# A change to a kernel

A Trainium2 kernel in raw Bass. Each change is traced through the code before it is run; then its result is given, and at the end why.

## The inputs

The reference program's inputs, by name, type and shape:

~~~text
L0_attn_x: float32 [1, 2048, 128]
L0_attn_phazor_init_re: float32 [128]
L0_attn_phazor_init_im: float32 [128]
L0_attn_phazor_angle: float32 [128]
L0_attn_ln_minus_ln_phazor_abs: float32 [128]
L0_attn_last_conv_re: float32 [128]
L0_attn_last_conv_im: float32 [128]
L0_attn_ln_phazor_scale: float32 [128]
L0_ffn_W_r: float32 [128, 128]
L0_ffn_W_k: float32 [128, 128]
L0_ffn_W_v: float32 [128, 128]
L0_ffn_mu_r: float32 [128]
L0_ffn_mu_k: float32 [128]
L1_attn_norm_g: float32 [128]
L1_attn_norm_b: float32 [128]
L1_attn_f_Win: float32 [512, 128]
L1_attn_f_convw: float32 [256, 1, 4]
L1_attn_f_convb: float32 [256]
L1_attn_f_Wx: float32 [40, 256]
L1_attn_f_Wdt: float32 [256, 8]
L1_attn_f_bdt: float32 [256]
L1_attn_f_Alog: float32 [256, 16]
L1_attn_f_D: float32 [256]
L1_attn_f_Wout: float32 [128, 256]
L1_attn_b_Win: float32 [512, 128]
L1_attn_b_convw: float32 [256, 1, 4]
L1_attn_b_convb: float32 [256]
L1_attn_b_Wx: float32 [40, 256]
L1_attn_b_Wdt: float32 [256, 8]
L1_attn_b_bdt: float32 [256]
L1_attn_b_Alog: float32 [256, 16]
L1_attn_b_D: float32 [256]
L1_attn_b_Wout: float32 [128, 256]
L1_ffn_ln1_g: float32 [128]
L1_ffn_ln1_b: float32 [128]
L1_ffn_ln2_g: float32 [128]
L1_ffn_ln2_b: float32 [128]
L1_ffn_wq: float32 [128, 128]
L1_ffn_bq: float32 [128]
L1_ffn_wk: float32 [128, 128]
L1_ffn_bk: float32 [128]
L1_ffn_wv: float32 [128, 128]
L1_ffn_bv: float32 [128]
L1_ffn_wo: float32 [128, 128]
L1_ffn_bo: float32 [128]
L1_ffn_gate_w: float32 [128, 8]
L1_ffn_gate_b: float32 [8]
L1_ffn_w1: float32 [8, 128, 512]
L1_ffn_b1: float32 [8, 512]
L1_ffn_w2: float32 [8, 512, 128]
L1_ffn_b2: float32 [8, 128]
~~~

## The kernel

This version passes the check below. Parts that the changes do not touch are left out, as marked.

~~~python
from contextlib import ExitStack
import numpy as np
import concourse.bass as bass
from concourse import mybir
F32 = mybir.dt.float32
BF16 = mybir.dt.bfloat16
I32 = mybir.dt.int32
ALU = mybir.AluOpType
ACT = mybir.ActivationFunctionType
AX = mybir.AxisListType
P = 128
T = 2048
NT = T // P
CH = 512
NCH = T // CH
TPC = CH // P
# ... lines 17 to 20 left out
NH, HD = 16, 8
NE, NF = 8, 512
NFB = NF // P
DI, NS, KC, DR = 256, 16, 4, 8
NB = DI // P
# ... lines 26 to 33 left out
class Shared:
# ... lines 35 to 38 left out
    def end_stage(self, nc):
        nc.clear_and_free_semaphores(self.sems)
        nc.all_engine_barrier()
        self.sems = []
def natural(dram):
    return dram.rearrange("o (i p) d -> p (o i) d", p=P)
def layer0_stage(nc, S, dr):
    with ExitStack() as ctx:
        def sb(name, shape, dt=F32):
            return ctx.enter_context(nc.sbuf_tensor(name, shape, dt))
        def sem(name):
            return S.enter_sem(nc, name)
        X = sb("l0_x", [P, NT, P])
# ... lines 52 to 78 left out
        ident_w = S.ident
        banks = S.banks
        x_in = [sem(f"l0_x_in{q}") for q in range(4)]
        vec_in, w_in = sem("l0_vec_in"), sem("l0_w_in")
        pool_c, dve_c, act_c = sem("l0_pool_chain"), sem("l0_dve_chain"), sem("l0_act_chain")
# ... lines 84 to 94 left out
        block = ctx.enter_context(nc.Block())
# ... lines 96 to 98 left out
        def _(sp):
            sp.dma_start(S.vec[:, :], dr["vecs"]).then_inc(vec_in, 16)
            for q in range(4):
                sp.dma_start(X[:, 4 * q:4 * q + 4, :], natural(dr["x"])[:, 4 * q:4 * q + 4, :]).then_inc(x_in[q], 16)
# ... lines 103 to 105 left out
        def _(pool):
            pool.iota(ti[:, :], pattern=[[1, T]], base=0, channel_multiplier=0).then_inc(tok_ready, 1)
            pool.memset(S.ident[:, :], 0.0).then_inc(pool_c, 1)
            pool.memset(S.flip[:, :], 0.0).then_inc(pool_c, 1)
            pool.memset(xpad[:, 0:1], 0.0).then_inc(pool_c, 1)
            pool.wait_ge(pool_c, 3)
            pool.affine_select(out=S.ident[:, :], in_=S.ident[:, :], compare_op=ALU.not_equal, fill=1.0,
                               base=0, pattern=[[-1, P]], channel_multiplier=1).then_inc(ident_ready, 1)
            pool.affine_select(out=S.flip[:, :], in_=S.flip[:, :], compare_op=ALU.not_equal, fill=1.0,
                               base=-(P - 1), pattern=[[1, P]], channel_multiplier=1).then_inc(ident_ready, 1)
# ... lines 116 to 122 left out
        def _(act):
            act.wait_ge(vec_in, 16)
            act.activation(decay, V("lnml"), ACT.Exp).then_inc(decay_ready, 1)
            act.wait_ge(decs_ready, 1)
            act.activation(r_abs, dec_s, ACT.Exp, scale=-1.0).then_inc(rabs_ready, 1)
            act.wait_ge(var_ready, 1)
            act.activation(lnv[:, :], w2v[:, :], ACT.Ln).then_inc(act_c, 1)
            act.wait_ge(act_c, 1)
            act.activation(rstd[:, :], lnv[:, :], ACT.Exp, scale=-0.5).then_inc(rstd_ready, 1)
# ... lines 132 to 135 left out
            act.activation(sinT[:, :], turns[:, :], ACT.Sin, scale=SIN_SCALE).then_inc(trig_ready, 1)
            act.wait_ge(turn_ready, 2)
            act.activation(cosT[:, :], whole[:, :], ACT.Sin, scale=SIN_SCALE).then_inc(trig_ready, 1)
# ... lines 139 to 144 left out
            act.activation(lnv[:, :], w2v[:, :], ACT.Ln).then_inc(act_c, 1)
            act.wait_ge(act_c, 2)
            act.activation(rstd[:, :], lnv[:, :], ACT.Exp, scale=-0.5).then_inc(rstd1_ready, 1)
            act.wait_ge(w2_ready, 1)
            act.activation(lnv[:, :], w2v[:, :], ACT.Ln).then_inc(act_c, 1)
            act.wait_ge(act_c, 3)
            act.activation(rstd2[:, :], lnv[:, :], ACT.Exp, scale=-0.5).then_inc(rstd2_ready, 1)
            for c in range(NCH):
                act.wait_ge(xh_psum, 2 * c + 1)
                act.activation(S.xh[:, 0, c * CH:(c + 1) * CH], banks[c][:, :], ACT.Copy).then_inc(act_c, 1)
                act.wait_ge(xh_psum, 2 * c + 2)
                act.activation(S.xh[:, 1, T - (c + 1) * CH:T - c * CH], banks[4 + c][:, :], ACT.Copy).then_inc(act_c, 1)
        @block.vector
        def _(dve):
            count = [0]
            def link(ins):
                count[0] += 1
                ins.then_inc(dve_c, 1)
                dve.wait_ge(dve_c, count[0])
# ... lines 164 to 167 left out
            for q in range(4):
                dve.wait_ge(x_in[q], 16)
                for i in range(4 * q, 4 * q + 4):
                    last = dve.bn_stats(st6[:, i, :], X[:, i, :])
            link(last)
            for i in range(NT):
                last = dve.bn_aggr(mv[:, i, :], st6[:, i, :])
            link(last)
            dve.tensor_scalar(w2v[:, :], mv[:, :, 1], EPS, None, ALU.add).then_inc(var_ready, 1)
            dve.wait_ge(rstd_ready, 1)
            for i in range(NT):
                dve.tensor_scalar(XN[:, i, :], X[:, i, :], mv[:, i, 0:1], rstd[:, i:i + 1],
# ... lines 180 to 183 left out
            link(dve.tensor_scalar(whole[:, :], turns[:, :], ROUND, -ROUND, ALU.add, ALU.add))
            link(dve.tensor_tensor(turns[:, :], turns[:, :], whole[:, :], ALU.subtract))
            link(dve.tensor_scalar(p_re[:, :], turns[:, :], 0.25, None, ALU.add))
            link(dve.tensor_scalar(p_im[:, :], p_re[:, :], ROUND, -ROUND, ALU.add, ALU.add))
            dve.sem_inc(turn_ready, 1)
            link(dve.tensor_tensor(whole[:, :], p_re[:, :], p_im[:, :], ALU.subtract))
            dve.sem_inc(turn_ready, 1)
            dve.wait_ge(rabs_ready, 1)
            link(dve.tensor_scalar(gate, r_abs, -1.0, 1.0, ALU.mult, ALU.add))
# ... lines 193 to 202 left out
            link(dve.scalar_tensor_tensor(out=in_im, in0=l_im, scalar=cosT[:, 1:2], in1=tmp3,
                                          op0=ALU.mult, op1=ALU.add))
            dve.tensor_scalar(p_re[:, :], cosT[:, :], a_re, None, ALU.mult)
            link(dve.tensor_scalar(p_im[:, :], cosT[:, :], a_im, None, ALU.mult))
            dve.scalar_tensor_tensor(out=p_re[:, :], in0=sinT[:, :], scalar=a_im, in1=p_re[:, :],
                                     op0=ALU.mult, op1=ALU.add)
            dve.wait_ge(xT_ready, NCH)
            link(dve.tensor_scalar(tmp1, a_re, -1.0, None, ALU.mult))
            link(dve.scalar_tensor_tensor(out=p_im[:, :], in0=sinT[:, :], scalar=tmp1, in1=p_im[:, :],
                                          op0=ALU.mult, op1=ALU.add))
# ... lines 213 to 215 left out
            dve.scalar_tensor_tensor(out=xr[:, :], in0=dx[:, :], scalar=V("mu_r"), in1=x_prev,
                                     op0=ALU.mult, op1=ALU.add).then_inc(mixin_ready, 1)
            dve.scalar_tensor_tensor(out=xk[:, :], in0=dx[:, :], scalar=V("mu_k"), in1=x_prev,
                                     op0=ALU.mult, op1=ALU.add).then_inc(mixin_ready, 1)
            dve.tensor_tensor_scan(turns[:, :], r_abs.to_broadcast([P, T]), p_re[:, :], in_re, ALU.mult, ALU.add)
            link(dve.tensor_tensor_scan(whole[:, :], r_abs.to_broadcast([P, T]), p_im[:, :], in_im,
                                        ALU.mult, ALU.add))
# ... lines 223 to 225 left out
            for c in range(NCH):
                sl = slice(c * CH, (c + 1) * CH)
# ... lines 228 to 231 left out
                dve.tensor_tensor(s_mix[:, sl], s_mix[:, sl], xr[:, sl], ALU.add).then_inc(mix_ready, 1)
            for c in range(NCH):
                dve.wait_ge(back_done, c + 1)
                link(dve.tensor_tensor(X[:, TPC * c:TPC * (c + 1), :], X[:, TPC * c:TPC * (c + 1), :],
                                       banks[c][:, :].rearrange("p (i d) -> p i d", d=P), ALU.add))
                for i in range(TPC * c, TPC * (c + 1)):
                    last = dve.bn_stats(st6[:, i, :], X[:, i, :])
            link(last)
            for i in range(NT):
                last = dve.bn_aggr(mv[:, i, :], st6[:, i, :])
            link(last)
            dve.tensor_scalar(w2v[:, :], mv[:, :, 1], EPS, None, ALU.add).then_inc(var1_ready, 1)
            dve.wait_ge(rstd1_ready, 1)
            for i in range(NT):
                last = dve.tensor_scalar(S.xn1[:, i, :], X[:, i, :], mv[:, i, 0:1], rstd[:, i:i + 1],
# ... lines 247 to 249 left out
            link(dve.tensor_scalar(w2v[:, :], w2v[:, :], EPS, None, ALU.add))
            dve.sem_inc(w2_ready, 1)
            link(dve.tensor_tensor(S.res[:, :, :], X[:, :, :], S.xn1[:, :, :], ALU.add))
# ... lines 253 to 300 left out
NG = 4
HG = NH // NG
DQ = 9 * HD
DM = DQ + 3
VW = 32
def attention_prep_stage(nc, S, dr):
    with ExitStack() as ctx:
        def sb(name, shape, dt=F32):
            return ctx.enter_context(nc.sbuf_tensor(name, shape, dt))
        def sem(name):
            return S.enter_sem(nc, name)
        W = sb("ap_w", [P, 3, P])
        bv = sb("ap_bv", [P, P])
# ... lines 314 to 316 left out
        banks = S.banks
        w_in, dve_c = sem("ap_w_in"), sem("ap_dve_chain")
        ones_ready, ones_in = sem("ap_ones_ready"), sem("ap_ones_in")
        hn_ready, qk_psum, v_psum = sem("ap_hn"), sem("ap_qk_psum"), sem("ap_v_psum")
        f_ready, hi_ready, v_ready = sem("ap_f"), sem("ap_hi"), sem("ap_v")
        rem1_ready, parts_ready = sem("ap_rem1"), sem("ap_parts_ready")
        stored = [sem("ap_stored_q"), sem("ap_stored_k")]
        block = ctx.enter_context(nc.Block())
# ... lines 325 to 327 left out
        def _(sp):
            for i, n in enumerate(("wq", "wk", "wv")):
                sp.dma_start(W[:, i, :], dr[n]).then_inc(w_in, 16)
            sp.dma_start(bv[:, :], dr["bv"]).then_inc(w_in, 16)
            sp.wait_ge(ones_ready, 1)
            for g in range(NG):
                sp.dma_start(S.ks[DQ:DM, HG * g * T:HG * (g + 1) * T].rearrange("r (h t) -> r h t", t=T),
                             S.ones[0:3, :].unsqueeze(1).to_broadcast([3, HG, T])).then_inc(ones_in, 16)
# ... lines 336 to 339 left out
            sp.wait_ge(ones_in, 16 * NG)
# ... lines 341 to 351 left out
                    act.activation(rem[:, c * CH:(c + 1) * CH], banks[4 * w + c][:, :], ACT.Identity,
                                   bias=V(bias)).then_inc(f_ready, 1)
                act.wait_ge(f_ready, NCH * (w + 1))
                act.activation(parts[:, 0, :], rem[:, :], ACT.Copy).then_inc(hi_ready, 1)
        @block.vector
        def _(dve):
            count = [0]
            def link(ins):
                count[0] += 1
                ins.then_inc(dve_c, 1)
                dve.wait_ge(dve_c, count[0])
            link(dve.tensor_copy(S.identb[:, :], S.ident[:, :]))
            dve.tensor_scalar(hn[:, :], S.xh[:, 0, :], V("ln1_g"), V("ln1_b"), ALU.mult, ALU.add).then_inc(hn_ready, 1)
            for w in range(2):
                dve.wait_ge(hi_ready, w + 1)
                link(dve.tensor_tensor(rem[:, :], rem[:, :], parts[:, 0, :], ALU.subtract))
                link(dve.tensor_copy(parts[:, 1, :], rem[:, :]))
                dve.tensor_tensor(parts[:, 2, :], rem[:, :], parts[:, 1, :], ALU.subtract).then_inc(parts_ready, 1)
# ... lines 370 to 378 stand in the diff
            pe.wait_ge(hn_ready, 1)
            for w in range(2):
                for c in range(NCH):
                    pe.matmul(banks[4 * w + c][:, :], W[:, w, :], hn[:, c * CH:(c + 1) * CH],
                              start=True, stop=True).then_inc(qk_psum, 1)
            pe.wait_ge(f_ready, NCH)
            for c in range(NCH):
                for i in range(TPC):
                    t = TPC * c + i
                    mm = pe.matmul(banks[c][:, P * i:P * (i + 1)], hn[:, P * t:P * (t + 1)], W[:, 2, :],
                                   start=True, stop=True)
                mm.then_inc(v_psum, 1)
def attention_stage(nc, S, dr):
    with ExitStack() as ctx:
        def sb(name, shape, dt=F32):
            return ctx.enter_context(nc.sbuf_tensor(name, shape, dt))
        def sem(name):
            return S.enter_sem(nc, name)
# ... lines 397 to 428 stand in the diff
                        sp.dma_start(S.qs[rows, h * T:(h + 1) * T],
                                     S.qk_dram[0][i:i + 1, HD * h:HD * (h + 1), :].to_broadcast([3, HD, T]))\
# ... lines 431 to 448 stand in the diff
            pool.wait_ge(pool_c, 1)
            pool.memset(vg[:, :, :, HD:HD + 1], 1.0).then_inc(pool_c, 1)
# ... lines 451 to 546 stand in the diff
                pe.wait_ge(probs_ready, s * (2 * NT) + (2 * kt + 4))
                for j in range(HG):
                    mm = pe.matmul(o_bank[VW * j:VW * (j + 1), :], vg[:, kt, j, :],
                                   probs[:, kt % 2, j // 2, CH * (j % 2):CH * (j % 2 + 1)],
# ... lines 551 to 591 stand in the diff
            return ctx.enter_context(nc.sbuf_tensor(name, shape, dt))
        def sem(name):
            return S.enter_sem(nc, name)
# ... lines 595 to 602 stand in the diff
        def _(sp):
            sp.dma_start(W[:, :], dr["wo"]).then_inc(w_in, 16)
            sp.dma_start(bo[:, :], dr["bo"]).then_inc(w_in, 16)
            sp.wait_ge(w_in, 32)
        @block.scalar
        def _(act):
            for c in range(NCH):
                act.wait_ge(oT_psum, c + 1)
                act.activation(oT[:, c * CH:(c + 1) * CH], banks[c][:, :], ACT.Copy).then_inc(oT_ready, 1)
# ... lines 612 to 619 stand in the diff
                pe.wait_ge(oT_ready, c + 1)
                for i in range(TPC):
                    t = TPC * c + i
                    mm = pe.matmul(banks[4 + c][:, P * i:P * (i + 1)], oT[:, P * t:P * (t + 1)], W[:, :],
                                   start=True, stop=True)
# ... lines 625 to 630 stand in the diff
                r = S.res[:, TPC * c:TPC * (c + 1), :]
                dve.wait_ge(proj_done, c + 1)
                dve.tensor_tensor(x2, x2, banks[4 + c][:, :].rearrange("p (i d) -> p i d", d=P), ALU.add).then_inc(dve_c, 1)
                dve.wait_ge(dve_c, 3 * c + 1)
                dve.tensor_tensor(x2, x2, bo[:, :].unsqueeze(1).to_broadcast([P, TPC, P]), ALU.add).then_inc(dve_c, 1)
                dve.wait_ge(dve_c, 3 * c + 2)
                dve.tensor_tensor(r, r, x2, ALU.add).then_inc(dve_c, 1)
# ... lines 638 to 644 stand in the diff
            S.ks = big.enter_context(nc.sbuf_tensor("at_ks", [P, NH * T], BF16))
            with ExitStack() as c2:
# ... lines 647 to 656 stand in the diff
BC3 = 3 * BC
def mamba_prep_stage(nc, S, dr, d):
    name = "fb"[d]
    with ExitStack() as ctx:
        def sb(n, shape, dt=F32):
            return ctx.enter_context(nc.sbuf_tensor(f"mp{name}_{n}", shape, dt))
        def sem(n):
            return S.enter_sem(nc, f"mp{name}_{n}")
        w_in_sb = sb("w_in", [P, 2 * DI])
        w_x = sb("w_x", [P, NB, BC3 + DR])
        w_dt = sb("w_dt", [P, DI])
        xm = sb("xm", [P, T])
        up = sb("up", [P, NB, T + KC - 1])
        rem = xm
        soft = up
        mid = sb("mid", [P, T], BF16)
        dtr = sb("dtr", [P, T])
        banks, lo4, hi4 = S.banks, S.psum[:, 0:T], S.psum[:, T:2 * T]
        w_load = sem("w_load")
        pad_ready, xm_ready, dve_c, act_c, pool_c = sem("pad"), sem("xm_r"), sem("dve_chain"), sem("act_chain"), sem("pool_chain")
        u_psum, u_out, z_psum, z_out = sem("u_psum"), sem("u_out"), sem("z_psum"), sem("z_out")
        conv_ready, u_ready = sem("conv"), sem("u_ready")
        xd_psum, hi_ready, dtr_ready, split_done = sem("xd_psum"), sem("hi"), sem("dtr_r"), sem("split")
        dt_psum, relu_ready, soft_ready, aexp_ready = sem("dt_psum"), sem("relu"), sem("soft"), sem("aexp")
        exp_ready = sem("exp_ready")
        block = ctx.enter_context(nc.Block())
# ... lines 683 to 691 left out
        def _(pool):
            pool.memset(up[:, :, 0:KC - 1], 0.0).then_inc(pad_ready, 1)
            if d == 0:
                pool.memset(S.sel[:, :], 0.0).then_inc(pool_c, 1)
                sel = S.sel[:, :].rearrange("k (j m) -> k j m", m=P)
                for r in range(3):
                    pool.wait_ge(pool_c, r + 1)
                    pool.affine_select(out=sel, in_=sel, compare_op=ALU.not_equal, fill=1.0, base=-BC * r,
                                       pattern=[[-1, BC], [0, P]], channel_multiplier=1).then_inc(pool_c, 1)
        @block.scalar
        def _(act):
# ... lines 703 to 716 left out
            act.activation(S.aneg[:, :], S.vec[:, a0:a0 + NB * NS], ACT.Exp).then_inc(aexp_ready, 1)
            for b in range(NB):
                act.wait_ge(dt_psum, b + 1)
                sf = soft[:, b, 0:T]
                act.activation(sf, (hi4, lo4)[b], ACT.Abs, bias=V(f"{name}_bdt{b}")).then_inc(act_c, 1)
            for b in range(NB):
                sf = soft[:, b, 0:T]
                act.wait_ge(act_c, b + 1)
                act.activation(sf, sf, ACT.Exp, scale=-1.0).then_inc(exp_ready, 1)
# ... lines 726 to 730 left out
        def _(dve):
            count = [0]
            def link(ins):
                count[0] += 1
                ins.then_inc(dve_c, 1)
                dve.wait_ge(dve_c, count[0])
            dve.tensor_scalar(xm[:, :], S.xh[:, d, :], V("norm_g"), V("norm_b"), ALU.mult, ALU.add).then_inc(xm_ready, 1)
            for b in range(NB):
                link(dve.tensor_scalar(S.diag[:, b, :], S.ident[:, :], V(f"{name}_D{b}"), None, ALU.mult))
            dve.wait_ge(pad_ready, 1)
            for b in range(NB):
                dve.wait_ge(u_out, b + 1)
                acc = S.dt[:, b, :]
                link(dve.tensor_scalar(acc, up[:, b, 0:T], V(f"{name}_convw{b}0"), V(f"{name}_convb{b}"),
                                       ALU.mult, ALU.add))
                for k in range(1, KC):
                    ins = dve.scalar_tensor_tensor(out=acc, in0=up[:, b, k:k + T], scalar=V(f"{name}_convw{b}{k}"),
                                                   in1=acc, op0=ALU.mult, op1=ALU.add)
# ... lines 749 to 760 left out
            for b in range(NB):
                dve.wait_ge(act_c, b + 1)
                dve.tensor_scalar(S.dt[:, b, :], (hi4, lo4)[b], V(f"{name}_bdt{b}"), 0.0, ALU.add,
                                  ALU.max).then_inc(relu_ready, 1)
            for b in range(NB):
                dve.wait_ge(relu_ready, b + 1)
                dve.wait_ge(soft_ready, b + 1)
                link(dve.tensor_tensor(S.dt[:, b, :], S.dt[:, b, :], soft[:, b, 0:T], ALU.add))
                link(dve.tensor_tensor(S.dtu[:, b, :], S.dt[:, b, :], S.u[:, b, :], ALU.mult))
        @block.tensor
        def _(pe):
            pe.wait_ge(w_load, 48)
            pe.wait_ge(xm_ready, 1)
            for which, done, free in ((0, u_psum, None), (1, z_psum, u_out)):
                for b in range(NB):
# ... lines 776 to 781 left out
                    mm.then_inc(done, 1)
# ... lines 783 to 798 left out
def mamba_scan_stage(nc, S, dr, d):
    name = "fb"[d]
    with ExitStack() as ctx:
        def sb(n, shape, dt=F32):
            return ctx.enter_context(nc.sbuf_tensor(f"ms{name}_{n}", shape, dt))
        def sem(n):
            return S.enter_sem(nc, f"ms{name}_{n}")
# ... lines 806 to 814 left out
        block = ctx.enter_context(nc.Block())
        @block.scalar
        def _(act):
            act.sem_inc(c_copied, 2)
            with act.Fori(0, NCH) as c:
                for n in range(NS):
                    act.wait_ge(scanned, c * (NB * NS) + NB * (n + 1))
                    act.sem_inc(turns, 1)
                    for b in range(NB):
                        act.activation(decay[:, n % 2, b, :], S.dt[:, b, bass.ds(c * CH, CH)], ACT.Exp,
                                       scale=S.aneg[:, NS * b + n:NS * b + n + 1]).then_inc(decay_ready, 1)
# ... lines 826 to 829 left out
        def _(dve):
            dve.sem_inc(scanned, 2 * NB)
            dve.sem_inc(b_free, 2 * NB)
            dve.sem_inc(y_free, NB)
            dve.wait_ge(first_ready, 1)
            with dve.Fori(0, NCH) as c:
                for n in range(NS):
                    dve.wait_ge(b_spread, c * NS + (n + 1))
                    dve.wait_ge(scanned, c * (NB * NS) + NB * (n + 1))
                    for b in range(NB):
                        dve.tensor_tensor(inject[:, n % 2, b, :], S.dtu[:, b, bass.ds(c * CH, CH)], b_bank[n % 2],
                                          ALU.mult).then_inc(b_free, 1)
                    for b in range(NB):
                        step = NB * n + b
                        dve.wait_ge(decay_ready, c * (NB * NS) + (step + 1))
                        dve.wait_ge(b_free, c * (NB * NS) + (step + 1 + 2 * NB))
                        dve.wait_ge(weighted, c * (NB * NS) + (step + 1 + 2 * NB))
                        dve.tensor_tensor_scan(S.h[:, b, n, :], decay[:, n % 2, b, :], inject[:, n % 2, b, :],
                                               S.h[:, b, n, CH - 1:CH], ALU.mult, ALU.add).then_inc(scanned, 1)
                dve.wait_ge(summed, c * NS + (NS + 2))
                for b in range(NB):
                    gated = S.zs[:, b, bass.ds(c * CH, CH)]
                    dve.tensor_tensor(gated, gated, y_bank[b], ALU.mult).then_inc(y_free, 1)
        @block.gpsimd
        def _(pool):
            pool.sem_inc(weighted, WC)
            pool.memset(S.h[:, :, :, CH - 1:CH], 0.0).then_inc(first_ready, 1)
            with pool.Fori(0, NCH) as c:
# ... lines 858 to 865 left out
        def _(pe):
            pe.sem_inc(summed, 2)
            def spread(c, n):
                cols = bass.ds(c * CH, CH)
# ... lines 870 to 875 left out
            with pe.Fori(0, NCH) as c:
                spread(c, 0)
                spread(c, 1)
                for b in range(NB):
                    pe.wait_ge(y_free, c * NB + (b + 1))
                    pe.matmul(y_bank[b], S.diag[:, b, :], S.u[:, b, bass.ds(c * CH, CH)],
                              start=True, stop=False)
                for n in range(NS):
                    for b in range(NB):
                        pe.wait_ge(weighted, c * (NB * NS) + (NB * n + b + 1 + WC))
                        mm = pe.matmul(y_bank[b], S.ident[:, :], hc[:, n % 2, b, :],
# ... lines 887 to 890 left out
def mamba_out_stage(nc, S, dr, d):
    name = "fb"[d]
    with ExitStack() as ctx:
        def sem(n):
            return S.enter_sem(nc, f"mo{name}_{n}")
        w_out = ctx.enter_context(nc.sbuf_tensor(f"mo{name}_w", [P, NB, P], F32))
        nat = ctx.enter_context(nc.sbuf_tensor(f"mo{name}_nat", [P, NCH, CH], F32))
        w_load, out_psum, nat_ready, turned, added = sem("w_load"), sem("psum"), sem("nat_ready"), sem("turned"), sem("added")
        banks = S.banks
        block = ctx.enter_context(nc.Block())
# ... lines 901 to 905 left out
        def _(pe):
# ... lines 907 to 914 left out
            if d:
                for c in range(NCH):
                    pe.wait_ge(nat_ready, c + 1)
                    pe.matmul(banks[4 + c], S.flip[:, :], nat[:, c, :], start=True, stop=True).then_inc(turned, 1)
        @block.scalar
        def _(act):
            if d:
                for c in range(NCH):
                    act.wait_ge(out_psum, c + 1)
                    act.activation(nat[:, c, :], banks[c], ACT.Copy).then_inc(nat_ready, 1)
        @block.vector
        def _(dve):
            for c in range(NCH):
                if d == 0:
                    dve.wait_ge(out_psum, c + 1)
                    r = S.res[:, TPC * c:TPC * (c + 1), :]
                    dve.tensor_tensor(r, r, banks[c].rearrange("p (i d) -> p i d", d=P), ALU.add).then_inc(added, 1)
                else:
                    dve.wait_ge(turned, c + 1)
                    for i in range(TPC):
                        r = S.res[:, NT - 1 - (TPC * c + i), :]
                        dve.tensor_tensor(r, r, banks[4 + c][:, P * i:P * (i + 1)], ALU.add).then_inc(added, 1)
def mamba(nc, S, dr):
    with ExitStack() as ctx:
        def sb(n, shape, dt=F32):
            return ctx.enter_context(nc.sbuf_tensor(f"m_{n}", shape, dt))
        S.u, S.zs, S.dt, S.dtu = (sb(n, [P, NB, T]) for n in ("u", "zs", "dt", "dtu"))
        S.bc = sb("bc", [BC3, T], BF16)
        S.sel = sb("sel", [BC3, BC * P], BF16)
        S.aneg = sb("aneg", [P, NB * NS])
        S.diag = sb("diag", [P, NB, P])
        for d in range(2):
            mamba_prep_stage(nc, S, dr, d)
            S.end_stage(nc)
            with ExitStack() as c2:
                S.h = c2.enter_context(nc.sbuf_tensor(f"m_h{d}", [P, NB, NS, CH], F32))
                mamba_scan_stage(nc, S, dr, d)
                S.end_stage(nc)
            mamba_out_stage(nc, S, dr, d)
            S.end_stage(nc)
def moe_prep_stage(nc, S, dr):
    with ExitStack() as ctx:
        def sb(n, shape, dt=F32):
            return ctx.enter_context(nc.sbuf_tensor(f"xp_{n}", shape, dt))
        def sem(n):
            return S.enter_sem(nc, f"xp_{n}")
# ... lines 961 to 967 left out
        banks = S.banks
        w_load, rank_ready, dve_c, act_c = sem("w_load"), sem("rank"), sem("dve_chain"), sem("act_chain")
        var_ready, rstd_ready, xn_ready, xn_psum, hn_ready = sem("var"), sem("rstd"), sem("xn_r"), sem("xn_psum"), sem("hn_r")
        lg_psum, oh_ready, ohT_psum, ohT_ready, b2_psum = sem("lg_psum"), sem("oh_r"), sem("ohT_psum"), sem("ohT_r"), sem("b2_psum")
        block = ctx.enter_context(nc.Block())
# ... lines 973 to 981 left out
        def _(pool):
            pool.iota(rank_i[:, :], pattern=[[-1, NE]], base=NE, channel_multiplier=0).then_inc(rank_ready, 1)
        @block.scalar
        def _(act):
            act.wait_ge(var_ready, 1)
            act.activation(lnv[:, :], lnv[:, :], ACT.Ln).then_inc(act_c, 1)
            act.wait_ge(act_c, 1)
            act.activation(rstd[:, :], lnv[:, :], ACT.Exp, scale=-0.5).then_inc(rstd_ready, 1)
            for c in range(NCH):
                act.wait_ge(xn_psum, c + 1)
                act.activation(S.hn2[:, c * CH:(c + 1) * CH], banks[c], ACT.Identity, bias=V("ln2_b"),
                               scale=V("ln2_g")).then_inc(hn_ready, 1)
# ... lines 994 to 997 left out
        def _(dve):
            count = [0]
            def link(ins):
                count[0] += 1
                ins.then_inc(dve_c, 1)
                dve.wait_ge(dve_c, count[0])
            for i in range(NT):
                last = dve.bn_stats(st6[:, i, :], S.xn1[:, i, :])
            link(last)
            for i in range(NT):
                last = dve.bn_aggr(mv[:, i, :], st6[:, i, :])
            link(last)
            dve.tensor_scalar(lnv[:, :], mv[:, :, 1], EPS, None, ALU.add).then_inc(var_ready, 1)
# ... lines 1011 to 1018 left out
            link(dve.tensor_tensor(lg[:, :, :], banks[4][:, 0:NT * NE].rearrange("p (i e) -> p i e", e=NE),
                                   gb[:, :].unsqueeze(1).to_broadcast([P, NT, NE]), ALU.add))
# ... lines 1021 to 1028 left out
            for c in range(NCH):
                dve.wait_ge(b2_psum, c + 1)
                r = S.res[:, TPC * c:TPC * (c + 1), :]
                dve.tensor_tensor(r, r, banks[4 + c].rearrange("p (i d) -> p i d", d=P), ALU.add).then_inc(dve_c, 1)
# ... lines 1033 to 1057 left out
def moe_stage(nc, S, dr):
    with ExitStack() as ctx:
        def sb(n, shape, dt=F32):
            return ctx.enter_context(nc.sbuf_tensor(f"xe_{n}", shape, dt))
        def sem(n):
            return S.enter_sem(nc, f"xe_{n}")
        w1, w2, b1 = sb("w1", [P, 2, NF]), sb("w2", [P, 2, NFB, P]), sb("b1", [P, 2, NFB])
        mid = sb("mid", [P, 2, NFB, CH])
        banks = S.banks
# ... lines 1067 to 1071 left out
        def _(sp):
            def load(e, par):
                sp.dma_start(w1[:, par, :], dr["w1"][bass.ds(e, 1)].rearrange("o h f -> h (o f)")).then_inc(w_load[par], 16)
                sp.dma_start(w2[:, par, :, :], dr["w2"][bass.ds(e, 1)].rearrange("o (b p) h -> p (o b) h", p=P))\
                    .then_inc(w_load[par], 16)
                sp.dma_start(b1[:, par, :], dr["b1"][bass.ds(e, 1)].rearrange("o p b -> p (o b)")).then_inc(w_load[par], 16)
# ... lines 1078 to 1084 left out
        def _(act):
            with act.Fori(0, NP) as ep:
                for par in range(2):
                    for c in range(NCH):
                        step = NCH * par + c
                        act.wait_ge(y_psum, ep * (2 * NCH) + (step + 1))
                        for f in range(NFB):
                            act.wait_ge(mid_psum, ep * (2 * NCH * NFB) + (NFB * step + f + 1))
# ... lines 1093 to 1095 left out
        def _(dve):
            dve.sem_inc(added, 2)
            with dve.Fori(0, NP) as ep:
                for par in range(2):
                    for c in range(NCH):
                        step = NCH * par + c
                        dve.wait_ge(y_psum, ep * (2 * NCH) + (step + 3))
# ... lines 1103 to 1109 left out
                        dve.wait_ge(added, ep * (2 * NCH) + (step + 3))
        @block.tensor
        def _(pe):
            pe.sem_inc(mid_ready, NFB)
            pe.sem_inc(y_psum, 2)
            def hidden(ep, par, c):
                step = NCH * par + c
                for f in range(NFB):
                    pe.wait_ge(mid_ready, ep * (2 * NCH * NFB) + (NFB * step + f + 1))
                    pe.matmul(banks[f], w1[:, par, P * f:P * (f + 1)], S.hn2[:, c * CH:(c + 1) * CH],
                              start=True, stop=True).then_inc(mid_psum, 1)
            def output(ep, par, c):
                step = NCH * par + c
                pe.wait_ge(added, ep * (2 * NCH) + (step + 1))
                pe.wait_ge(mid_ready, ep * (2 * NCH * NFB) + (NFB * (step + 2)))
# ... lines 1125 to 1140 left out
        S.hn2 = ctx.enter_context(nc.sbuf_tensor("x_hn2", [P, T], F32))
        S.oh = ctx.enter_context(nc.sbuf_tensor("x_oh", [P, NT, NE], F32))
# ... lines 1143 to 1146 left out
def build(nc, dr, out, upto=9):
    with ExitStack() as ctx:
        S = Shared()
        S.sems = []
        S.ident = ctx.enter_context(nc.sbuf_tensor("ident", [P, P], F32))
        S.flip = ctx.enter_context(nc.sbuf_tensor("flip", [P, P], F32))
        S.vec = ctx.enter_context(nc.sbuf_tensor("vec", [P, NV], F32))
        S.res = ctx.enter_context(nc.sbuf_tensor("res", [P, NT, P], F32))
        S.xn1 = ctx.enter_context(nc.sbuf_tensor("xn1", [P, NT, P], F32))
        S.xh = ctx.enter_context(nc.sbuf_tensor("xh", [P, 2, T], F32))
        psum = ctx.enter_context(nc.psum_tensor("psum", [P, 8 * CH], F32))
        S.psum = psum
        S.banks = [psum[:, i * CH:(i + 1) * CH] for i in range(8)]
        S.sc01, S.sc23 = psum[:, 0:2 * CH], psum[:, 2 * CH:4 * CH]
# ... lines 1161 to 1207 left out
def kernel(**inputs):
# ... lines 1209 to 1212 left out
    dr = {k: nc.dram_tensor(f"in_{k}", v.shape, mybir.dt.from_np(v.dtype), kind="ExternalInput").ap()
# ... lines 1214 to 1218 left out
~~~

## The check

Each version is built for the chip and then run in the instruction-level simulator with its race detector on. The run must end, and the outputs must be finite and agree with the reference within bounds. A version can fail by a data race, a semaphore race, a deadlock, NaN or inf, wrong values, a read of memory that it has not written, or a refusal by the build. The simulator fills memory that was never written with NaN and refuses most reads of bytes that still belong to an earlier tile.

## Change 1, to the kernel above

~~~diff
--- before.py
+++ after.py
@@ -370,9 +370,10 @@
             dve.wait_ge(w_in, 64)
             for c in range(NCH):
                 dve.wait_ge(v_psum, c + 1)
-                dve.tensor_tensor(S.v[:, TPC * c:TPC * (c + 1), :],
-                                  banks[c][:, :].rearrange("p (i d) -> p i d", d=P),
-                                  bv[:, :].unsqueeze(1).to_broadcast([P, TPC, P]), ALU.add).then_inc(v_ready, 1)
+                for i in range(TPC):
+                    dve.tensor_tensor(S.v[:, :, TPC * c + i, :],
+                                      banks[c][:, P * i:P * (i + 1)].rearrange("p (g d) -> p g d", g=NG),
+                                      bv[:, :].rearrange("p (g d) -> p g d", g=NG), ALU.add).then_inc(v_ready, 1)
         @block.tensor
         def _(pe):
             pe.wait_ge(w_in, 64)
@@ -397,32 +398,41 @@
         vg = sb("at_vg", [P, NT, HG, VW])
         probs = sb("at_probs", [P, 2, 2, 2 * CH])
         osb = sb("at_osb", [P, CH])
-        mpart = sb("at_mpart", [P, HG * NT, NCH])
-        mx = sb("at_mx", [P, HG * NT])
-        mrem = sb("at_mrem", [P, HG * NT])
-        m3 = sb("at_m3", [P, 3, HG * NT], BF16)
-        MR = 3 * HG * NT // 2
-        mrow = sb("at_mrow", [MR, 2, P], BF16)
+        ROWS = HG * TPC
+        NMAX = ROWS * NCH
+        PER = 5
+        LAST = -(-NMAX // PER)
+        mpart = sb("at_mpart", [P, ROWS, NCH])
+        mx = sb("at_mx", [P, ROWS])
+        mrem = sb("at_mrem", [P, ROWS])
+        m3 = sb("at_m3", [P, 3, ROWS], BF16)
+        mrow = sb("at_mrow", [3 * ROWS, P], BF16)
         rden = sb("at_rden", [P, TPC, HG])
         s_banks = [[S.banks[0], S.banks[1]], [S.banks[2], S.banks[3]]]
         s_pair = S.sc01, S.sc23
         o_bank, t_bank, m_bank = S.banks[4], S.banks[5], [S.banks[6], S.banks[7]]
-        t_bf = t_bank[:, :].bitcast(BF16)
+        t_bf = t_bank.bitcast(BF16)
         q_in = [sem(f"at_q_in{g}") for g in range(NG)]
         k_in = [sem(f"at_k_in{g}") for g in range(NG)]
         mrow_in = sem("at_mrow_in")
-        dve_c, act_c, pool_c = sem("at_dve_chain"), sem("at_act_chain"), sem("at_pool_chain")
+        dve_c, pool_c, sp_c, pe_c = (sem(f"at_{n}_chain") for n in ("dve", "pool", "sp", "pe"))
         max_scores, max_free = sem("at_max_scores"), sem("at_max_free")
         m3_ready, mT_psum, mrow_ready = sem("at_m3"), sem("at_mT"), sem("at_mrow_ready")
-        scores, scores_free = sem("at_scores"), sem("at_scores_free")
+        scores = sem("at_scores")
         probs_ready, probs_free = sem("at_probs_ready"), sem("at_probs_free")
         vg_ready = sem("at_vg_ready")
         o_copied, o_turned, o_normed = sem("at_o_copied"), sem("at_o_turned"), sem("at_o_normed")
         block = ctx.enter_context(nc.Block())
         HT = HG * T
+        NSTEP = NG * NCH
+        assert NCH == 4
+        def group_of(s):
+            return (s >> 2) & 3
+        def chunk_of(s):
+            return s & 3
         @block.sync
         def _(sp):
-            for g in range(NG):
+            def load(g):
                 for h in range(HG * g, HG * (g + 1)):
                     for i in range(3):
                         rows = slice(3 * HD * i, 3 * HD * (i + 1))
@@ -431,18 +441,21 @@
                             .then_inc(q_in[g], 16)
                         sp.dma_start(S.ks[rows, h * T:(h + 1) * T],
                                      S.qk_dram[1][:, HD * h:HD * (h + 1), :]).then_inc(k_in[g], 16)
-            def place_max(g, done):
-                sp.wait_ge(mrow_ready, done)
+            def place_max(s):
+                sp.wait_ge(mrow_ready, s + 1)
+                sp.sem_inc(sp_c, 1)
                 for r in range(3):
                     for j in range(HG):
-                        k = r * HG + j
-                        half, at = divmod(k * NT, MR)
-                        sp.dma_start(S.qs[DQ + r:DQ + r + 1, bass.ds(g * HT + j * T, T)].rearrange("o (i p) -> o i p", p=P),
-                                     mrow[at:at + NT, half, :]).then_inc(mrow_in, 16)
-            place_max(0, 1)
-            with sp.Fori(0, NG - 1) as g:
-                place_max(g + 1, g + 2)
-            sp.wait_ge(mrow_in, 16 * 3 * HG * NG)
+                        sp.dma_start(S.qs[DQ + r:DQ + r + 1, bass.ds(group_of(s) * HT + chunk_of(s) * CH + j * T, CH)]
+                                     .rearrange("o (i p) -> o i p", p=P),
+                                     mrow[ROWS * r + TPC * j:ROWS * r + TPC * (j + 1), :]).then_inc(mrow_in, 16)
+            load(0)
+            place_max(0)
+            for g in range(1, NG):
+                load(g)
+            with sp.Fori(1, NSTEP) as s:
+                place_max(s)
+            sp.wait_ge(mrow_in, 16 * 3 * HG * NSTEP)
         @block.gpsimd
         def _(pool):
             pool.memset(vg[:, :, :, :], 0.0).then_inc(pool_c, 1)
@@ -451,96 +464,107 @@
             pool.wait_ge(pool_c, 2)
             with pool.Fori(0, NG) as g:
                 pool.wait_ge(probs_free, g * (NCH * NT) + 2)
+                pool.sem_inc(pool_c, 1)
                 pool.tensor_copy(vg[:, :, :, 0:HD],
-                                 S.v[:, :, bass.ds(g * (HG * HD), HG * HD)].rearrange("p i (j d) -> p i j d", d=HD))\
+                                 S.v[:, bass.ds(g, 1), :, :].rearrange("p o i (j d) -> p (o i) j d", d=HD))\
                     .then_inc(vg_ready, 1)
         @block.scalar
         def _(act):
-            with act.Fori(0, NG) as g:
-                with act.Fori(0, NCH) as qc:
-                    s = g * NCH + qc
-                    for kt in range(NT):
-                        act.wait_ge(probs_free, s * NT + (kt + 1))
-                        for p in range(2):
-                            act.wait_ge(scores, s * (2 * NT) + (2 * kt + p + 1))
-                            act.activation(probs[:, kt % 2, p, :], s_pair[p][:, :], ACT.Exp,
-                                           scale=float(HD) ** -0.5).then_inc(probs_ready, 1)
+            with act.Fori(0, NSTEP) as s:
+                for kt in range(NT):
+                    act.wait_ge(probs_free, s * NT + (kt + 1))
+                    for p in range(2):
+                        act.wait_ge(scores, s * (2 * NT) + (2 * kt + p + 1))
+                        act.activation(probs[:, kt % 2, p, :], s_pair[p], ACT.Exp,
+                                       scale=float(HD) ** -0.5).then_inc(probs_ready, 1)
         @block.vector
         def _(dve):
-            count = [0]
-            def max_unit(unit, row):
-                for kc in range(NCH):
-                    dve.wait_ge(max_scores, unit * NCH + (kc + 1))
-                    dve.reduce_max(mpart[:, row, kc:kc + 1], m_bank[kc % 2][:, :], AX.X).then_inc(max_free, 1)
-            def max_group(n, first=False):
-                base = n * 6
-                dve.wait_ge(max_free, n * (HG * NT * NCH) + (HG * NT * NCH + 2))
+            def maxima(s, lo, hi):
+                for m in range(lo, min(hi, NMAX)):
+                    row, kc = divmod(m, NCH)
+                    dve.wait_ge(max_scores, s * NMAX + (m + 1))
+                    dve.reduce_max(mpart[:, row, kc:kc + 1], m_bank[m % 2], AX.X).then_inc(max_free, 1)
+            def split_max(s, first=False):
+                dve.wait_ge(max_free, s * NMAX + (NMAX + 2))
                 dve.tensor_reduce(mx[:, :], mpart[:, :, :], AX.X, ALU.max).then_inc(dve_c, 1)
-                dve.wait_ge(dve_c, base + 1)
+                dve.wait_ge(dve_c, s * 6 + 1)
                 dve.tensor_scalar(mrem[:, :], mx[:, :], -1.0, None, ALU.mult).then_inc(dve_c, 1)
-                dve.wait_ge(dve_c, base + 2)
+                dve.wait_ge(dve_c, s * 6 + 2)
                 dve.tensor_copy(m3[:, 0, :], mrem[:, :]).then_inc(dve_c, 1)
-                dve.wait_ge(dve_c, base + 3)
+                dve.wait_ge(dve_c, s * 6 + 3)
                 dve.tensor_tensor(mrem[:, :], mrem[:, :], m3[:, 0, :], ALU.subtract).then_inc(dve_c, 1)
-                dve.wait_ge(dve_c, base + 4)
+                dve.wait_ge(dve_c, s * 6 + 4)
                 dve.tensor_copy(m3[:, 1, :], mrem[:, :]).then_inc(dve_c, 1)
-                dve.wait_ge(dve_c, base + 5)
+                dve.wait_ge(dve_c, s * 6 + 5)
                 dve.tensor_tensor(m3[:, 2, :], mrem[:, :], m3[:, 1, :], ALU.subtract).then_inc(dve_c, 1)
-                dve.wait_ge(dve_c, base + 6)
+                dve.wait_ge(dve_c, s * 6 + 6)
                 dve.sem_inc(m3_ready, 1)
+            def place_rows(s, first=False):
                 if not first:
-                    dve.wait_ge(mrow_in, n * (16 * 3 * HG))
-                dve.wait_ge(mT_psum, n + 1)
-                dve.tensor_copy(mrow[:, :, :], t_bf[0:MR, 0:2 * P].rearrange("r (a q) -> r a q", a=2))\
-                    .then_inc(mrow_ready, 1)
-            def finish(g, qc, s):
-                dve.wait_ge(probs_free, (s + 1) * NT + 2)
-                dve.tensor_copy(osb[:, :], o_bank[:, :]).then_inc(o_copied, 1)
+                    dve.wait_ge(mrow_in, s * (16 * 3 * HG))
+                dve.wait_ge(mT_psum, s + 1)
+                dve.tensor_copy(mrow[:, :], t_bf[0:3 * ROWS, 0:P]).then_inc(mrow_ready, 1)
+            def take_out(s):
+                dve.wait_ge(probs_free, s * NT + (NT + 2))
+                dve.tensor_copy(osb[:, :], o_bank).then_inc(o_copied, 1)
+            def norm_out(s):
                 dve.wait_ge(o_turned, s + 1)
-                turned = t_bank[:, :].rearrange("p (i j c) -> p i j c", i=TPC, c=VW)
+                turned = t_bank.rearrange("p (i j c) -> p i j c", i=TPC, c=VW)
                 dve.reciprocal(rden[:, :, :], turned[:, :, :, HD]).then_inc(o_normed, 1)
-                dve.wait_ge(o_normed, 2 * s + 1)
-                dve.tensor_tensor(S.o[:, bass.ds(qc * TPC, TPC), bass.ds(g * (HG * HD), HG * HD)]
-                                  .rearrange("p i (j d) -> p i j d", d=HD),
+                dve.wait_ge(o_normed, s * 2 + 3)
+                width = TPC * HG * HD
+                dve.tensor_tensor(S.v.rearrange("p g i c -> p (g i c)")[:, bass.ds(s * width, width)]
+                                  .rearrange("p (i j d) -> p i j d", i=TPC, d=HD),
                                   turned[:, :, :, 0:HD], rden[:, :, :].unsqueeze(3).to_broadcast([P, TPC, HG, HD]),
                                   ALU.mult).then_inc(o_normed, 1)
-                dve.wait_ge(o_normed, 2 * s + 2)
+                dve.wait_ge(o_normed, s * 2 + 4)
+            def step(s, first=False, last=False):
+                for kt in range(NT):
+                    if not first and kt == 1:
+                        take_out(s - 1)
+                    if not last:
+                        maxima(s + 1, PER * kt, PER * (kt + 1))
+                    if not first and kt == 3:
+                        norm_out(s - 1)
+                    if not last and kt == LAST:
+                        split_max(s + 1)
+                        place_rows(s + 1)
             dve.sem_inc(max_free, 2)
             dve.sem_inc(o_copied, 1)
-            for j in range(HG):
-                for kt in range(NT):
-                    max_unit(NT * j + kt, NT * j + kt)
-            max_group(0, first=True)
-            with dve.Fori(0, NG - 1) as g:
-                for qc in range(NCH):
-                    for kt in range(NT):
-                        max_unit(g * (HG * NT) + (HG * NT + NT * qc + kt), NT * qc + kt)
-                    finish(g, qc, g * NCH + qc)
-                max_group(g + 1)
-            for qc in range(NCH):
-                finish(NG - 1, qc, (NG - 1) * NCH + qc)
+            dve.sem_inc(o_normed, 2)
+            maxima(0, 0, NMAX)
+            split_max(0)
+            place_rows(0, first=True)
+            step(0, first=True)
+            with dve.Fori(1, NSTEP - 1) as s:
+                step(s)
+            step(NSTEP - 1, last=True)
+            take_out(NSTEP - 1)
+            norm_out(NSTEP - 1)
         @block.tensor
         def _(pe):
-            def max_unit(unit, head, kt):
-                for kc in range(NCH):
-                    pe.wait_ge(max_free, unit * NCH + (kc + 1))
-                    pe.matmul(m_bank[kc % 2][:, :], S.qs[0:DQ, bass.ds(head * T + kt * P, P)],
-                              S.ks[0:DQ, bass.ds(head * T + kc * CH, CH)], start=True, stop=True)\
+            def maxima(s, lo, hi):
+                heads, queries = group_of(s) * HT, group_of(s) * HT + chunk_of(s) * CH
+                for m in range(lo, min(hi, NMAX)):
+                    row, kc = divmod(m, NCH)
+                    j, i = divmod(row, TPC)
+                    pe.wait_ge(max_free, s * NMAX + (m + 1))
+                    pe.matmul(m_bank[m % 2], S.qs[0:DQ, bass.ds(queries + (j * T + i * P), P)],
+                              S.ks[0:DQ, bass.ds(heads + (j * T + kc * CH), CH)], start=True, stop=True)\
                         .then_inc(max_scores, 1)
             def turn_max(n):
                 pe.wait_ge(m3_ready, n)
-                flat = m3[:, :, :].rearrange("p r i -> p (r i)")
-                for a in range(2):
-                    mm = pe.transpose(t_bf[0:MR, P * a:P * (a + 1)], flat[:, MR * a:MR * (a + 1)], S.identb[:, :])
-                mm.then_inc(mT_psum, 1)
-            def score(g, qc, s, kt):
-                for p in range(2):
-                    pe.wait_ge(probs_ready, s * (2 * NT) + (2 * kt + p + 1))
-                    for b in range(2):
-                        j = 2 * p + b
-                        mm = pe.matmul(s_banks[p][b], S.ks[0:DM, bass.ds(g * HT + (j * T + kt * P), P)],
-                                       S.qs[0:DM, bass.ds(g * HT + (qc * CH + j * T), CH)], start=True, stop=True)
-                    mm.then_inc(scores, 1)
+                pe.sem_inc(pe_c, 1)
+                pe.transpose(t_bf[0:3 * ROWS, 0:P], m3[:, :, :].rearrange("p r i -> p (r i)"),
+                             S.identb[:, :]).then_inc(mT_psum, 1)
+            def score(s, kt, p):
+                heads, queries = group_of(s) * HT, group_of(s) * HT + chunk_of(s) * CH
+                pe.wait_ge(probs_ready, s * (2 * NT) + (2 * kt + p + 1))
+                for b in range(2):
+                    j = 2 * p + b
+                    mm = pe.matmul(s_banks[p][b], S.ks[0:DM, bass.ds(heads + (j * T + kt * P), P)],
+                                   S.qs[0:DM, bass.ds(queries + j * T, CH)], start=True, stop=True)
+                mm.then_inc(scores, 1)
             def weigh(s, kt):
                 if kt == 0:
                     pe.wait_ge(o_copied, s + 1)
@@ -551,41 +575,47 @@
                                    start=(kt == 0), stop=(kt == NT - 1), tile_position=(0, VW * j))
                 mm.then_inc(probs_free, 1)
             def turn_out(s):
+                pe.wait_ge(mrow_ready, s + 1)
                 pe.wait_ge(o_copied, s + 2)
                 for i in range(TPC):
                     mm = pe.transpose(t_bank[:, P * i:P * (i + 1)], osb[:, P * i:P * (i + 1)], S.ident[:, :])
                 mm.then_inc(o_turned, 1)
+            def step(s, first=False, last=False):
+                pe.wait_ge(mrow_in, s * (16 * 3 * HG) + 16 * 3 * HG)
+                for kt in range(NT):
+                    m = PER * kt
+                    score(s, kt, 0)
+                    if not last:
+                        maxima(s + 1, m, m + 2)
+                    if kt:
+                        if kt == 1:
+                            pe.wait_ge(vg_ready, group_of(s) + 1)
+                        weigh(s, kt - 1)
+                    elif not first:
+                        weigh(s - 1, NT - 1)
+                    if not first and kt == 2:
+                        turn_out(s - 1)
+                    score(s, kt, 1)
+                    if not last:
+                        maxima(s + 1, m + 2, m + PER)
+                        if kt == LAST + 1:
+                            pe.wait_ge(o_normed, s * 2 + 2)
+                            turn_max(s + 2)
             pe.sem_inc(probs_free, 2)
             pe.sem_inc(probs_ready, 2)
             pe.wait_ge(q_in[0], 16 * 3 * HG)
             pe.wait_ge(k_in[0], 16 * 3 * HG)
-            for j in range(HG):
-                for kt in range(NT):
-                    max_unit(NT * j + kt, j, kt)
+            maxima(0, 0, NMAX)
             turn_max(1)
-            def group(g, qc, more):
-                s = g * NCH + qc
-                for kt in range(NT):
-                    score(g, qc, s, kt)
-                    if more:
-                        max_unit(g * (HG * NT) + qc * NT + (HG * NT + kt), g * HG + HG + qc, kt)
-                    if kt >= 1:
-                        weigh(s, kt - 1)
-                weigh(s, NT - 1)
-                turn_out(s)
-            with pe.Fori(0, NG - 1) as g:
-                for n in range(1, NG):
-                    pe.wait_ge(q_in[n], 16 * 3 * HG)
-                    pe.wait_ge(k_in[n], 16 * 3 * HG)
-                with pe.Fori(0, NCH) as qc:
-                    pe.wait_ge(vg_ready, g + 1)
-                    pe.wait_ge(mrow_in, g * (16 * 3 * HG) + 16 * 3 * HG)
-                    group(g, qc, True)
-                turn_max(g + 2)
-            pe.wait_ge(vg_ready, NG)
-            pe.wait_ge(mrow_in, NG * 16 * 3 * HG)
-            with pe.Fori(0, NCH) as qc:
-                group(NG - 1, qc, False)
+            step(0, first=True)
+            for n in range(1, NG):
+                pe.wait_ge(q_in[n], 16 * 3 * HG)
+                pe.wait_ge(k_in[n], 16 * 3 * HG)
+            with pe.Fori(1, NSTEP - 1) as s:
+                step(s)
+            step(NSTEP - 1, last=True)
+            weigh(NSTEP - 1, NT - 1)
+            turn_out(NSTEP - 1)
 def attention_out_stage(nc, S, dr):
     with ExitStack() as ctx:
         def sb(name, shape, dt=F32):
@@ -595,8 +625,10 @@
         W = sb("ao_w", [P, P])
         bo = sb("ao_bo", [P, P])
         oT = sb("ao_oT", [P, T])
+        nat = sb("ao_nat", [P, NT, P])
         w_in, oT_psum, oT_ready, proj_done, dve_c = (sem("ao_w_in"), sem("ao_oT_psum"), sem("ao_oT_ready"),
                                                      sem("ao_proj"), sem("ao_dve_chain"))
+        nat_ready = sem("ao_nat_ready")
         banks = S.banks
         block = ctx.enter_context(nc.Block())
         @block.sync
@@ -612,8 +644,9 @@
         @block.tensor
         def _(pe):
             for c in range(NCH):
+                pe.wait_ge(nat_ready, c + 1)
                 for i in range(TPC):
-                    mm = pe.transpose(banks[c][:, P * i:P * (i + 1)], S.o[:, TPC * c + i, :], S.ident[:, :])
+                    mm = pe.transpose(banks[c][:, P * i:P * (i + 1)], nat[:, TPC * c + i, :], S.ident[:, :])
                 mm.then_inc(oT_psum, 1)
             pe.wait_ge(w_in, 32)
             for c in range(NCH):
@@ -625,6 +658,10 @@
                 mm.then_inc(proj_done, 1)
         @block.vector
         def _(dve):
+            for c in range(NCH):
+                tiles = slice(TPC * c, TPC * (c + 1))
+                dve.tensor_copy(nat[:, tiles, :].rearrange("p i (g d) -> p g i d", g=NG),
+                                S.v[:, :, tiles, :]).then_inc(nat_ready, 1)
             dve.wait_ge(w_in, 32)
             for c in range(NCH):
                 x2 = S.xn1[:, TPC * c:TPC * (c + 1), :]
@@ -638,7 +675,7 @@
 def attention(nc, S, dr):
     with ExitStack() as ctx:
         S.qk_dram = [nc.dram_tensor(f"{n}_parts", [3, P, T], BF16).ap() for n in "qk"]
-        S.v = ctx.enter_context(nc.sbuf_tensor("at_v", [P, NT, P], F32))
+        S.v = ctx.enter_context(nc.sbuf_tensor("at_v", [P, NG, NT, HG * HD], F32))[:, :, :, :]
         S.identb = ctx.enter_context(nc.sbuf_tensor("identb", [P, P], BF16))
         with ExitStack() as big:
             S.qs = big.enter_context(nc.sbuf_tensor("at_qs", [P, NH * T], BF16))
@@ -647,10 +684,8 @@
                 S.ones = c2.enter_context(nc.sbuf_tensor("at_ones", [3, T], BF16))
                 attention_prep_stage(nc, S, dr)
                 S.end_stage(nc)
-            with ExitStack() as c2:
-                S.o = S.v
-                attention_stage(nc, S, dr)
-                S.end_stage(nc)
+            attention_stage(nc, S, dr)
+            S.end_stage(nc)
         attention_out_stage(nc, S, dr)
         S.end_stage(nc)
 BC = 2 * NS
~~~

### Trace

1. The hunks, in the diff's order.
   - Prep vector: sixteen adds fill `S.v` in a [P, NG, NT, 32] layout, and `v_ready` rises by 16 instead of 4.
   - Attention buffers: `mpart`, `mx`, `mrem`, `m3` and `mrow` shrink. `sp_c` and `pe_c` appear, `act_c` and `scores_free` go, and `group_of` and `chunk_of` are new.
   - Sync: `load(g)`, then `place_max(s)` for 16 steps, writing `S.qs` rows 72 to 74.
   - Pool: `vg` is copied from one group of `S.v`.
   - Scalar: one loop over 16 steps.
   - Vector: `maxima`, `split_max`, `place_rows`, `take_out`, `norm_out`; `S.v` receives the output.
   - Tensor: maxima of step s+1 run inside step s, banks 0 to 7 in use.
   - Output stage: `nat` and `nat_ready`. Allocation: `S.v` is 4-D and `S.o` goes.

2. Prep shapes. For c=0, i=0, the bank slice of 128 columns becomes [P, 4, 32], `bv` becomes [P, 4, 32], and `S.v[:, :, 0, :]` is [P, 4, 32]. For c=3, i=3 the tile is 15. `dve.wait_ge(w_in, 64)` and `dve.wait_ge(v_psum, c + 1)` stay ahead. The printed lines show no wait on `v_ready`, and its larger total could only exceed an old threshold. Some prep lines are left out. All of `S.v` is written before the stage barrier.

3. Constants. ROWS=16, NMAX=64, LAST=13, NSTEP=16. PE issues maxima 0–4 at kt=0, 60–63 at kt=12, and none at kt=13. The vector engine uses the same ranges. Each maximum m uses bank 6 or 7 by m%2, and 64 is even, so parity continues across steps.

4. Are banks 6 and 7 reused too early? `max_free` starts at 2, and maximum m of step s waits for 64s+m+1, meaning global index minus 2 has been reduced. At s=1, m=0 the wait is 65 = 2+63, so index 62 is done. At s=15, m=63 it is 1024, again two back. The reductions wait on `max_scores` at 64s+m+1. `split_max(s)` waits for 64s+66, which is every reduction through step s. These counts close.

5. Row placement. Row 4j+i holds queries at group·8192 + chunk·512 + j·2048 + i·128. The transpose of [P, 48] gives 48 partitions, and `mrow[16r+4j : 16r+4j+4, :]` supplies four 128-element pieces of the 512-column destination. At s=15, j=3 the destination ends at 24576+1536+6144+512 = 32768, exactly NH·T. `& 3` keeps the loop value in range.

6. Could `mrow_in` be satisfied by a later step's DMAs? The total after step s is 192(s+1). `place_max(s+1)` needs `mrow_ready` = s+2, which needs `turn_max(s+2)`. PE issues that at kt=14 of step s, after its own wait for 192(s+1). The vector wait 192s in `place_rows(s)` likewise precedes the increment that releases `place_max(s)`. The increments cannot mix, and the full counts mean landed data, as the DMA page of the Trainium skill requires.

7. Bank 5 carries both transposes. `turn_out(s-1)` waits for `mrow_ready` only at s, yet `place_rows(s)` read the bank for increment s+1. Is that read still open? PE at the top of step s waits for `mrow_in` at 192(s+1), whose DMAs followed `mrow_ready` s+1. The read is therefore complete before kt=2. For the final `turn_out(15)` the threshold is 16, the whole total. In the other direction, `turn_max(s+2)` waits for `o_normed` at 2s+2: the initial 2 plus two per `norm_out` through s-1. At s=0 that is 2, at s=14 it is 30. Both directions are ordered, so no PE write meets a vector read in bank 5.

8. Bank 4 and `osb`. `weigh(s, 0)` waits for `o_copied` at s+1, which is 1 initially plus `take_out` through s-1. `take_out(s-1)` waits for `probs_free` at 16(s-1)+18 = 16s+2, reached by `weigh(s-1, 15)` at kt=0. The last, `take_out(15)`, needs 258 = 2+256. `osb` is rewritten only after `norm_out` has waited on `o_turned`, so the transposes have read it.

9. Does the interleaving deadlock? At kt=0 the vector engine reduces 0–4 as PE issues them. At kt=1 PE issues 5 and 6, needing only 3 and 4, then waits for `take_out`, whose input PE finished at kt=0. The vector engine meets `take_out` before maximum 5, so it is free. At kt=2 PE turns the output. The vector engine needs it after maximum 19, and PE can reach 19 because reductions proceed. At kt=13 the vector engine stops for `mT_psum`, which PE supplies at kt=14 with no further reduction required. Step 0 omits output work, and step 15 omits maxima. There is no cycle.

10. Scores and probabilities. Score index q=32s+2kt+p waits for `probs_ready` q+1 from an initial 2, so banks 0–3 alternate two back. `weigh(s, kt)` waits for 32s+2kt+4, both halves done. ACT waits for 16s+kt+1 on `probs_free`, covering slot kt%2. Delaying `weigh(s-1, 15)` to kt=0 of step s still precedes ACT's need for it at kt=1.

11. `S.v` is input and output together. Step s writes columns 128s to 128s+127, which is group s//4, tiles 4(s%4) onward. Can this destroy values the pool has not copied? The pool copies group g after `probs_free` reaches 64g+2. PE waits for `vg_ready` at g+1 before `weigh(4g, 0)`, and `norm_out(4g)` comes after every weigh of that step. The copy is finished before its group is overwritten, and other groups have disjoint bytes. `vg` itself is replaced only after `weigh(4g-1, 15)`.

12. Query and key loads. Before step 1, PE waits for groups 1 to 3; step 0 touches group 0 only. Rows 0 to 71 and rows 72 to 74 are disjoint. `o_normed` counts on the vector engine are 2s+3 and 2s+4, starting from 2, and match. The split chain takes six increments per step. The increments of `sp_c` and `pe_c`, and those of `pool_c` beyond 2, have no waiter in the diff.

13. Output stage. `nat` [P, 4, 4, 32] views match on both sides and restore column 32g+8j+d. PE waits for `nat_ready` c+1 before each read. `nat` adds 8 KiB after the `big` scope has closed, so growth is harmless. The pool touches SBUF only, and vector inputs from PSUM are one per instruction.

14. Forecast. The riskiest access is the overwrite of `S.v` by `norm_out`, closed by `pe.wait_ge(vg_ready, group_of(s) + 1)`; next is bank 5, closed by the `mrow_in` wait opening each step. What remains is the builder's handling of shift and mask expressions in register offsets, which the Trainium skill does not say. A pass is expected.

Verdict before the run: it passes the check (chance of passing: 83 in 100).

### Result

The version passed the check.

## Why change 1 passed

A near version deadlocked:

~~~text
DeadlockException: Deadlock detected!
simulate(): machine quiescent with 7 timeline(s) still parked — deadlock:
  Core 0: DVE waits for PE, PE waits for DVE.
  The program has branches, so an instruction said to be still to come may never run.
  Core 0: DVE is stuck at I-1432 (TensorReduce, kernel.py:486): at_max_scores (Sem113) is 135 and must be >= 136. PE I-2260 (Matmult, kernel.py:552) adds 1 on each pass of its loop, and PE is stuck in that loop at I-2371; 63 more instructions would add to it.
[cut]
~~~

From that version to this one:

~~~diff
--- before.py
+++ after.py
@@ -521,8 +521,8 @@
             def step(s, first=False, last=False):
                 for kt in range(NT):
+                    if not first and kt == 1:
+                        take_out(s - 1)
                     if not last:
                         maxima(s + 1, PER * kt, PER * (kt + 1))
-                    if not first and kt == 1:
-                        take_out(s - 1)
                     if not first and kt == 3:
                         norm_out(s - 1)
~~~

The easiest place to break was the vector engine's order at `kt == 1`. There PE runs `maxima(s + 1, m, m + 2)`, so indices 5 and 6, then `weigh(s, kt - 1)`. For `weigh(s, 0)` that begins with `pe.wait_ge(o_copied, s + 1)`. PE issues indices 7 to 9 only later in the same trip.

In the passing version the vector engine calls `take_out(s - 1)` before `maxima(s + 1, PER * kt, PER * (kt + 1))`. Its wait on `probs_free` at 16s+2 is met by `weigh(s - 1, NT - 1)`, issued at kt=0. So `o_copied` rises before the vector engine asks for index 5.

The near version swaps the two. The message shows `at_max_scores` at 135 with 136 required. The wait `s * NMAX + (m + 1)` gives 136 for call 2 and m=7, which is made inside step 1. PE had issued m=5 and m=6 of that call (134, 135). It likely stopped at `o_copied` >= 2, since the message does not name its wait. That increment sits in `take_out(0)`, now behind index 7. Step 0 escapes because `o_copied` starts at 1 and no output is due.

The rule comes from the code: each in-order stream must reach its increment before a wait that depends on it.

The trace in hindsight. Step 9 decided it: it placed PE's indices 5 and 6 before the wait on `take_out`, and saw that "The vector engine meets take_out before maximum 5". The near run shows that `take_out` must not stand behind index 7. The result settles the doubt left in step 14 about shift and mask expressions in register offsets, as far as build and simulator go. Step 2 rested partly on left-out prep lines, where a wait on `v_ready` might stand; the pass shows no fault there in the simulator. Behaviour on a chip is not run.

To carry over. When work of the next step is interleaved with the current one on two in-order engines, list both streams for one trip and check that each engine reaches its increment before any wait that needs the other's later half of the trip.
